# A change to a kernel

A Trainium2 kernel in raw Bass. Each change is traced through the code before it is run; then its result is given, and at the end why.

## The inputs

From the reference program:

~~~python
kernel_name = 'mk_adaln_attn_ffn_d2_seqx_r8_8de148'
~~~

The reference program's inputs, by name, type and shape:

~~~text
x: float32 [16, 128, 128]
cond_1024: float32 [16, 128]
L0_attn_key: float32 [256, 2, 128]
L0_attn_value: float32 [256, 2, 128]
L0_attn_in_proj_weight: float32 [384, 128]
L0_attn_out_weight: float32 [128, 128]
L0_cond2_weight_matrix: float32 [256, 128]
L0_cond2_W_proj: float32 [128, 128]
L0_cond2_b_proj: float32 [128]
L0_ffn_W_fc: float32 [512, 128]
L0_ffn_b_fc: float32 [512]
L0_ffn_A_fc: float32 [16, 128]
L0_ffn_B_fc: float32 [512, 16]
L0_ffn_W_proj: float32 [128, 512]
L0_ffn_b_proj: float32 [128]
L0_ffn_A_proj: float32 [16, 512]
L0_ffn_B_proj: float32 [128, 16]
L1_cond_Wx: float32 [128, 128]
L1_cond_Wh: float32 [128, 128]
L1_cond_b: float32 [128]
L1_attn_w_a: float32 [128, 128]
L1_attn_w_x: float32 [128, 128]
L1_attn_w_out: float32 [128, 64]
L1_attn_mat_v_real: float32 [64, 64]
L1_attn_mat_v_imag: float32 [64, 64]
L1_attn_last_hidden_real: float32 [64]
L1_attn_last_hidden_imag: float32 [64]
L1_cond2_Wxz: float32 [128, 128]
L1_cond2_bxz: float32 [128]
L1_cond2_Whz: float32 [128, 128]
L1_cond2_bhz: float32 [128]
L1_cond2_Wxr: float32 [128, 128]
L1_cond2_bxr: float32 [128]
L1_cond2_Whr: float32 [128, 128]
L1_cond2_bhr: float32 [128]
L1_cond2_Wxh: float32 [128, 128]
L1_cond2_bxh: float32 [128]
L1_cond2_Whh: float32 [128, 128]
L1_cond2_bhh: float32 [128]
L1_cond2_Whq: float32 [128, 128]
L1_cond2_bhq: float32 [128]
L1_ffn_Win: float32 [128, 64]
L1_ffn_bin_: float32 [64]
L1_ffn_W1: float32 [64, 16]
L1_ffn_b1: float32 [64, 16]
L1_ffn_W2: float32 [64, 16]
L1_ffn_b2: float32 [64]
L1_ffn_Wout: float32 [64, 128]
L1_ffn_bout: float32 [128]
~~~

## The kernel

This version passes the check below. Parts that the changes do not touch are left out, as marked.

~~~python
from contextlib import ExitStack
import numpy as np
import concourse.bass as bass
import concourse.mybir as mybir
F32 = mybir.dt.float32
F16 = mybir.dt.float16
BF16 = mybir.dt.bfloat16
I32 = mybir.dt.int32
ACT = mybir.ActivationFunctionType
ALU = mybir.AluOpType
AX = mybir.AxisListType
B, T, D = 16, 128, 128
TOK = B * T
NH, HD = 16, 8
F = 512
FB = F // 128
R = 16
NI = 64
NK = 8
CT = 8
CH = CT * B
NCH = T // CT
TILE = 512
NT = TOK // TILE
HB = B // 2
NEWTON_PER_CHUNK = 3
RSQRT_MAGIC = float(0x5f3759df)
RSQRT_STEPS = 3
QMAX = 127.0
ROUND = 12582912.0
def bc(ap, axis, n):
    v = ap.unsqueeze(axis)
    return v.to_broadcast(list(v.shape[:axis]) + [n] + list(v.shape[axis + 1:]))
def build(nc, d, out):
    with ExitStack() as ctx:
        def sb(name, shape, dt=F32):
            return ctx.enter_context(nc.sbuf_tensor(name, shape, dt))
        def sem(name):
            return ctx.enter_context(nc.semaphore(name))
        psum = ctx.enter_context(nc.psum_tensor("psum", [128, 8, 512], F32))
        bank = [psum[:, i, :] for i in range(8)]
        x_all = sb("x_all", [128, TOK])
        cond = sb("cond", [128, B])
        w_qkv = sb("w_qkv", [128, 3, 128])
        w_o = sb("w_o", [128, 128])
        ident = sb("ident", [128, 128])
        ones = sb("ones", [128, 128])
        kmask = sb("kmask", [128, 8])
        vmask = sb("vmask", [128, 8])
        rep_f = sb("rep_f", [128, CT, 128])
        rep = sb("rep", [128, CT, 128], BF16)
        c2_w = sb("c2_w", [128, 3, 128])
        c2_b = sb("c2_b", [128, 1])
        w_ff = sb("w_ff", [128, 2, F])
        a_ff = sb("a_ff", [R, 128 + F])
        b_ff = sb("b_ff", [R, F + 128])
        bias_ff = sb("bias_ff", [128, FB + 1])
# ... lines 58 to 62 left out
        a_t = sb("a_t", [128, 128])
        a_n = sb("a_n", [128, 128])
# ... lines 65 to 73 left out
        w2 = sb("w2", [128, NK])
        b2 = sb("b2", [64, 1])
        w_y = sb("w_y", [128, 128])
# ... lines 77 to 92 stand in the diff
        psumr = sb("psumr", [128, NH])
        prec = sb("prec", [128, NH])
        pt_par = sb("pt_par", [128, 2, 2, CH])
        attn = sb("attn", [128, NH, HD])
        attn_t = sb("attn_t", [128, CH])
        xx = sb("xx", [128, 2, 128])
        dd = sb("dd", [128, 128])
        two_i = sb("two_i", [128, 128])
        fro = sb("fro", [128, 4])
        wabs = sb("wabs", [128, 2, F])
        wq = sb("wq", [128, 2, F])
        wq2 = sb("wq2", [128, 2, F])
        wmax = sb("wmax", [128, 2])
        wrow = sb("wrow", [2, 128])
        wtop = sb("wtop", [2, 1])
        wdiag = sb("wdiag", [2, 2])
        wscale = sb("wscale", [128, 2])
        wrem = sb("wrem", [128, 3, 2])
        winv = sb("winv", [128, 2])
        w_eff = sb("w_eff", [128, 2, F])
        u_c2 = sb("u_c2", [128, B])
        u_pr = sb("u_pr", [128, B])
# ... lines 115 to 121 left out
        c_hi = sb("c_hi", [128, B], F16)
        c_lo = sb("c_lo", [128, B], F16)
# ... lines 124 to 156 left out
        hg = sb("hg", [128, 2, CT, B])
        hg_hi = sb("hg_hi", [128, B], F16)
        hg_lo = sb("hg_lo", [128, B], F16)
        y_g = sb("y_g", [128, 2 * CH])
        s_ff = sb("s_ff", [128, 2 * CH])
# ... lines 162 to 172 stand in the diff
             "s_psub", "s_exp", "s_psum", "s_prec", "s_pt", "s_ptb", "s_pv", "s_att", "s_attt", "s_attc", "s_o",
             "s_res"))
        (n_t, n_d, n_x, n_ev) = (sem(n) for n in ("n_t", "n_d", "n_x", "n_ev"))
        (f_lg, f_lgc, f_fc, f_ge, f_pr, f_x) = (sem(n) for n in ("f_lg", "f_lgc", "f_fc", "f_ge", "f_pr", "f_x"))
        (split_w, split_b, split_c, r_mm, r_h16, r_h, r_low) = (
            sem(n) for n in ("split_w", "split_b", "split_c", "r_mm", "r_h16", "r_h", "r_low"))
        (a_mm, a_cp, a_sq, a_mag, a_y, a_yy, a_myy, a_den, a_inv, a_root, a_fac, a_a4, a_xc, a_roll, a_xn, u_mm, u_cp, s_init, s_m, s_red, s_s,
         y_mm, x_1, v_inv, v_out) = (sem(n) for n in (
             "a_mm", "a_cp", "a_sq", "a_mag", "a_y", "a_yy", "a_myy", "a_den", "a_inv", "a_root", "a_fac", "a_a4", "a_xc", "a_roll", "a_xn",
             "u_mm", "u_cp", "s_init", "s_m", "s_red", "s_s", "y_mm", "x_1", "v_inv", "v_out"))
        (g_rmm, g_zmm, g_cmm, g_rs, g_zs, g_oz, g_hs, g_rh16, g_rh, g_rlo, g_zhs, g_ps, g_h16, g_h, g_hlo) = (
            sem(n) for n in ("g_rmm", "g_zmm", "g_cmm", "g_rs", "g_zs", "g_oz", "g_hs", "g_rh16", "g_rh", "g_rlo",
                             "g_zhs", "g_ps", "g_h16", "g_h", "g_hlo"))
        (y_pe, y_cp, i_mm, i_cp, q_re, q_mm, q_x, w2_set, o_mm, g_mm, g_cp, stored) = (sem(n) for n in (
            "y_pe", "y_cp", "i_mm", "i_cp", "q_re", "q_mm", "q_x", "w2_set", "o_mm", "g_mm", "g_cp", "stored"))
# ... lines 188 to 202 stand in the diff
                             (w_out2[:, :], "w_out2"), (v_ri[:, :, :], "v_ri"), (h0_ri[:, :], "h0_ri"),
                             (w_gx[:, :, :], "w_gx"), (b_in4[:, :, :], "b_in4"), (w_q[:, :], "w_q"),
                             (b_q[:, :], "b_q"), (w_in[:, :], "w_in"), (b_in[:, :], "b_in"), (w1[:, :], "w1"),
                             (b1[:, :], "b1"), (w2[:, :], "w2"), (b2[:, :], "b2"), (w_y[:, :], "w_y"),
                             (b_y[:, :], "b_y")):
                sp.dma_start(dst, d[src]).then_inc(ld_l1, 16)
            with sp.Fori(0, NCH // 2) as p:
                sp.wait_ge(q_x, p + 1)
# ... lines 211 to 217 stand in the diff
            pool.memset(q_par[:, :, :, :], 0.0).then_inc(zeros_set, 1)
            pool.memset(pt_par[:, :, :, :], 0.0).then_inc(zeros_set, 1)
            pool.memset(vinv_r[:, :], 0.0).then_inc(zeros_set, 1)
            pool.memset(g_out[:, :, :, :], 0.0).then_inc(zeros_set, 1)
            pool.memset(vinv_i[:, :], 0.0).then_inc(zeros_set, 1)
            pool.memset(s_end[:, :, :], 0.0).then_inc(zeros_set, 1)
            pool.wait_ge(ld_att, ATT_LOADS)
            pool.tensor_copy(rep[:, :, :], rep_f[:, :, :]).then_inc(rep_set, 1)
            pool.wait_ge(ld_rec, 16)
# ... lines 227 to 232 stand in the diff
                if i:
                    pool.wait_ge(w2_set, 1)
                pool.tensor_tensor(w2_d[half, :, :], bc(ident[half, half], 1, NK), bc(w2[half, :], 2, 64),
                                   ALU.mult).then_inc(w2_set, 1)
# ... lines 237 to 240 left out
            pool.tensor_tensor(b_r1[:, :, :], b_in4[:, :, :], b_s[:, 0, :, :], ALU.subtract).then_inc(split_b, 1)
# ... lines 242 to 244 left out
            pool.tensor_tensor(b_s[:, 2, :, :], b_r1[:, :, :], b_s[:, 1, :, :], ALU.subtract).then_inc(split_b, 1)
        ZEROS = 7
        FFN_AT = ({0: (1,), 1: (2,), 2: (3, 4), 3: (5, 6), 4: (7,)}, {5: (0,)})
        RELU_AT = ({0: (5,), 1: (6,), 3: (7,)}, {4: (0,), 5: (1, 2), 6: (3, 4)})
        def gate(w, par):
# ... lines 250 to 281 stand in the diff
            def newton_x(n):
# ... lines 283 to 351 stand in the diff
                    pe.wait_ge(f_lgc, t - 1)
                pe.matmul(bank[t % 2][:, :], c2_w[:, 2, :], x_all[:, TILE * t:TILE * t + TILE],
                          start=True, stop=True).then_inc(f_lg, 1)
                pe.wait_ge(f_lgc, t + 1)
                for k in range(FB):
                    if t >= 1:
                        pe.wait_ge(f_ge, FB * (t - 1) + k + 1)
                    pe.matmul(bank[2 + k][:, :], w_eff[:, 0, 128 * k:128 * k + 128], logits[:, t % 2, :],
# ... lines 360 to 362 left out
                for k in range(FB):
                    pe.wait_ge(f_ge, FB * t + k + 1)
                    mm = pe.matmul(bank[6][:, :], w_eff[:, 1, 128 * k:128 * k + 128], g_ff[:, t % 2, k, :],
                                   start=(k == 0), stop=(k == FB - 1))
# ... lines 367 to 369 left out
            for k in range(2):
                mm = pe.matmul(bank[7][:, 128 * k:128 * k + 128], v_ri[:, k, :], w_out2[0:64, :],
# ... lines 372 to 378 left out
            def bias(ps, w, first):
# ... lines 380 to 422 left out
            def tick(k, par, rnn, front, scan, gru, y_, ffn, pair):
                c1, c2, c3, c4 = k - 1, k - 2, k - 3, k - 4
                odd = 1 - par
                for j in range(CT):
# ... lines 427 to 494 left out
                    if front and j == 7:
                        pe.wait_ge(a_xn, c1 + 1)
                        pe.matmul(bank[4][:, 256:384], vinv_i[:, :], xc[:, odd, 0:2, 0:CT, :],
                                  start=False, stop=True).then_inc(u_mm, 1)
                    if j == 7 and rnn is True and not (isinstance(k, int) and k == NCH - 1):
                        pe.wait_ge(r_h16, CT * k + CT)
                        rnn_in(k + 1, odd)
            pe.wait_ge(v_inv, 4)
            rnn_in(0, 0)
# ... lines 504 to 540 stand in the diff
                    if t >= 2 and k == 0:
                        act.wait_ge(f_pr, t - 1)
                    act.activation(g_ff[:, t % 2, k, :], bank[2 + k][:, :], ACT.Gelu,
                                   bias=bias_ff[:, k:k + 1]).then_inc(f_ge, 1)
            act.wait_ge(ld_l1, L1_LOADS)
# ... lines 546 to 549 left out
            def tick(k, par, rnn, front, scan, gru, y_, ffn, pair):
                c1, c2, c3, c4 = k - 1, k - 2, k - 3, k - 4
                odd = 1 - par
                for j in range(CT):
                    cols = slice(B * j, B * j + B)
                    if gru:
# ... lines 556 to 560 left out
                        act.activation(g_omz[:, :], gate(1, odd)[:, cols], ACT.Sigmoid,
                                       scale=-1.0).then_inc(g_oz, 1)
# ... lines 563 to 568 left out
                    if ffn and par == 0 and j == 5:
                        act.wait_ge(g_mm, pair + 1)
                        act.activation(g_s[:, :], bank[7][0:64, 0:2 * CH], ACT.Identity,
                                       bias=b2[:, 0:1]).then_inc(g_cp, 1)
                    if front and j in (4, 5, 6):
                        square_step(c1, j - 4)
                    if front and j == 7:
# ... lines 576 to 582 left out
                        act.activation(xc[:, odd, 0, 1:CT + 1, :], xc[:, odd, 2, 1:CT + 1, :], ACT.Copy,
                                       scale=-1.0).then_inc(a_xn, 1)
# ... lines 585 to 592 left out
                    if y_ and j == 2:
                        act.wait_ge(y_pe, c4 + 1)
                        act.activation(y_g[:, CH * par:CH * par + CH], bank[6][:, CH * par:CH * par + CH],
                                       ACT.Identity, bias=b_q[:, 0:1]).then_inc(y_cp, 1)
                    if front and j == 7:
                        act.wait_ge(u_mm, c1 + 1)
                        u = bank[4][:, 256:384].rearrange("p (c n) -> p n c", c=2)
                        act.activation(u_first[:, :, :], u[:, 0:HB, :], ACT.Copy)
                        act.activation(m3[:, 0:NI - HB, :, 2], u[:, HB:NI, :], ACT.Copy).then_inc(u_cp, 1)
                    if ffn and par == 1 and j == 4:
                        act.wait_ge(i_mm, pair + 1)
                        act.activation(s_ff[:, :], bank[7][:, 256:512], ACT.Identity,
                                       bias=b_in[:, 0:1]).then_inc(i_cp, 1)
                        act.wait_ge(i_cp, pair + 1)
                    if ffn:
                        for kk in RELU_AT[par].get(j, ()):
                            act.activation(relu[:, kk, :], s_ff[:, :], ACT.Relu, bias=b1[:, kk:kk + 1],
                                           scale=w1[:, kk:kk + 1]).then_inc(q_re, 1)
# ... lines 611 to 657 stand in the diff
            dve.scalar_tensor_tensor(wrem[:, 1, :], wrem[:, 0, :], -QMAX - 1, top, ALU.mult, ALU.add).then_inc(s_div, 1)
            dve.wait_ge(s_div, 2)
# ... lines 660 to 695 stand in the diff
                                         ALU.mult, ALU.add).then_inc(n_d, 1)
# ... lines 697 to 758 stand in the diff
                    dve.wait_ge(f_fc, FB * (t - 1))
                dve.tensor_tensor(by_b(logits[:, t % 2, :]), by_b(bank[t % 2][:, :]), bc(u_pr[:, :], 1, TILE // B),
                                  ALU.add).then_inc(f_lgc, 1)
                dve.wait_ge(f_pr, t + 1)
                xt = x_all[:, TILE * t:TILE * t + TILE]
                dve.scalar_tensor_tensor(xt, bank[6][:, :], bias_ff[:, FB:FB + 1], xt,
                                         ALU.add, ALU.add).then_inc(f_x, 1)
            dve.wait_ge(zeros_set, ZEROS)
            dve.wait_ge(n_ev, NEWTON_PER_CHUNK * NCH)
            dve.tensor_copy(vinv_r[0:64, 0:64], xx[0:64, 1, 0:64]).then_inc(v_inv, 1)
            dve.tensor_copy(vinv_r[64:128, 64:128], xx[64:128, 1, 64:128]).then_inc(v_inv, 1)
            dve.tensor_copy(vinv_i[0:64, 0:64], xx[0:64, 1, 64:128]).then_inc(v_inv, 1)
            dve.tensor_scalar(vinv_i[64:128, 64:128], xx[64:128, 1, 0:64], -1.0, None, ALU.mult).then_inc(v_inv, 1)
            dve.wait_ge(ld_l1, L1_LOADS)
# ... lines 773 to 835 left out
            def tick(k, par, rnn, front, scan, gru, y_, ffn, pair):
                c1, c2, c3, c4 = k - 1, k - 2, k - 3, k - 4
                odd = 1 - par
                for j in range(CT):
# ... lines 840 to 883 left out
                    if scan and j == 5:
                        dve.wait_ge(y_mm, c2 + 1)
                        x1 = x_all[:, bass.ds(c2 * CH, CH)]
                        dve.tensor_tensor(x1, bank[6][:, 0:CH], x1, ALU.add).then_inc(x_1, 1)
                    if front and j in (4, 5, 6):
                        rsqrt_y(c1, j - 4)
                    if front and j == 4:
                        a_inverse(c1)
                    if front and j == 6:
                        scan_inputs(c1, odd)
                    if front and j == 7:
                        a_quads(c1)
                    if ffn and par == 0 and j == 6:
                        dve.wait_ge(q_mm, pair + 1)
                        at = bass.ds(pair * 2 * CH, 2 * CH)
# ... lines 899 to 904 stand in the diff
             5 <= k <= NCH + 4, (k - 5) // 2)
    for k in range(5):
        one(k)
    with eng.Fori(0, NCH // 2 - 3) as i:
        tick(2 * i + 5, 1, True, True, True, True, True, True, i)
        tick(2 * i + 6, 0, True, True, True, True, True, True, i)
    for k in range(NCH - 1, NCH + 5):
        one(k)
# ... lines 913 to 969 left out
~~~

## The check

Each version is built for the chip and then run in the instruction-level simulator with its race detector on. The run must end, and the outputs must be finite and agree with the reference within bounds. A version can fail by a data race, a semaphore race, a deadlock, NaN or inf, wrong values, a read of memory that it has not written, or a refusal by the build. The simulator fills memory that was never written with NaN and refuses most reads of bytes that still belong to an earlier tile.

## Change 1, to the kernel above

~~~diff
--- before.py
+++ after.py
@@ -77,16 +77,16 @@
         b_y = sb("b_y", [128, 1])
         prod = sb("prod", [128, NT, TILE])
         wts = sb("wts", [128, TOK])
-        smax = sb("smax", [128, TILE // B])
-        ssum = sb("ssum", [128, TILE // B])
-        srec = sb("srec", [128, TILE // B])
+        smax = sb("smax", [128, NT, TILE // B])
+        ssum = sb("ssum", [128, NT, TILE // B])
+        srec = sb("srec", [128, NT, TILE // B])
         qin = sb("qin", [128, 2, CH])
         q_par = sb("q_par", [128, 2, 2, CH])
         kbd = sb("kbd", [128, 2, CT, 8, 16])
         v_s = sb("v_s", [128, 2, 3, 128], BF16)
         v_r1 = sb("v_r1", [128, 128])
         v_r2 = sb("v_r2", [128, 128])
-        vbd = sb("vbd", [128, CT * 2, 8, 8])
+        vbd = sb("vbd", [128, 2, CT * 2, 8, 8])
         pmax = sb("pmax", [128, NH])
         pshift = sb("pshift", [128, NH, 16])
         probs = sb("probs", [128, NH, 16])
@@ -162,11 +162,15 @@
         relu = sb("relu", [128, NK, 2 * CH])
         w2_d = sb("w2_d", [128, NK, 64])
         g_s = sb("g_s", [64, 2 * CH])
-        ld_x, ld_att, ld_ff, ld_v, ld_rec, ld_l1 = (sem(n) for n in ("ld_x", "ld_att", "ld_ff", "ld_v", "ld_rec", "ld_l1"))
+        ld_w, ld_u, ld_x, ld_att, ld_ff, ld_v, ld_rec, ld_l1 = (
+            sem(n) for n in ("ld_w", "ld_u", "ld_x", "ld_att", "ld_ff", "ld_v", "ld_rec", "ld_l1"))
         zeros_set, rep_set, q_setup, h0_set, s_div = (sem(n) for n in ("zeros_set", "rep_set", "q_setup", "h0_set", "s_div"))
         (c_prod, c_sum, c_max, c_sub, c_exp, c_tot, c_rec, c_wts) = (
             sem(n) for n in ("c_prod", "c_sum", "c_max", "c_sub", "c_exp", "c_tot", "c_rec", "c_wts"))
-        (w_dve, w_pe, w_act) = (sem(n) for n in ("setup_dve", "setup_pe", "setup_act"))
+        (w_abs, w_max, w_row, w_top, w_diag, w_spread, w_scale, w_quot, w_err, w_lora, w_effs) = (sem(n) for n in (
+            "w_abs", "w_max", "w_row", "w_top", "w_diag", "w_spread", "w_scale", "w_quot", "w_err", "w_lora", "w_effs"))
+        (u_1, u_g, u_2, u_w, n_sq, n_fro, n_neg, n_sum, n_rec, n_x0) = (sem(n) for n in (
+            "u_1", "u_g", "u_2", "u_w", "n_sq", "n_fro", "n_neg", "n_sum", "n_rec", "n_x0"))
         (s_qin, s_qkv, s_qpar, s_kbd, s_v1, s_v2, s_vs, s_vrep, s_vbd, s_sc, s_pmax, s_psub, s_exp, s_psum, s_prec,
          s_pt, s_ptb, s_pv, s_att, s_attt, s_attc, s_o, s_res) = (sem(n) for n in (
              "s_qin", "s_qkv", "s_qpar", "s_kbd", "s_v1", "s_v2", "s_vs", "s_vrep", "s_vbd", "s_sc", "s_pmax",
@@ -188,15 +192,15 @@
         block = ctx.enter_context(nc.Block())
         @block.sync
         def _(sp):
-            sp.dma_start(x_all[:, :], d["x"]).then_inc(ld_x, 16)
-            sp.dma_start(cond[:, :], d["cond"]).then_inc(ld_x, 16)
-            for dst, src in ((w_qkv[:, :, :], "w_qkv"), (w_o[:, :], "w_o"), (ident[:, :], "ident"),
+            sp.dma_start(w_ff[:, :, :], d["w_ff"]).then_inc(ld_w, 16)
+            sp.dma_start(ident[:, :], d["ident"]).then_inc(ld_w, 16)
+            for t in range(NT):
+                at = slice(TILE * t, TILE * t + TILE)
+                sp.dma_start(x_all[:, at], d["x"][:, at]).then_inc(ld_x, 16)
+            for dst, src in ((w_qkv[:, :, :], "w_qkv"), (w_o[:, :], "w_o"),
                              (kmask[:, :], "kmask"), (vmask[:, :], "vmask"), (rep_f[:, :, :], "rep")):
                 sp.dma_start(dst, d[src]).then_inc(ld_att, 16)
-            for dst, src in ((a_t[:, :], "a_t"), (a_n[:, :], "a_n")):
-                sp.dma_start(dst, d[src]).then_inc(ld_v, 16)
-            for dst, src in ((w_ff[:, :, :], "w_ff"), (a_ff[:, :], "a_ff"), (b_ff[:, :], "b_ff"),
-                             (bias_ff[:, :], "bias_ff"), (c2_w[:, :, :], "c2_w"), (c2_b[:, :], "c2_b")):
+            for dst, src in ((a_ff[:, :], "a_ff"), (b_ff[:, :], "b_ff"), (bias_ff[:, :], "bias_ff")):
                 sp.dma_start(dst, d[src]).then_inc(ld_ff, 16)
             sp.dma_start(w_rec[:, :, :], d["w_rec"]).then_inc(ld_rec, 16)
             for dst, src in ((w_rnn[:, :], "w_rnn"), (w_ax[:, :, :], "w_ax"),
@@ -211,7 +215,7 @@
                 sp.dma_start(out[:, bass.ds(p * 2 * CH, 2 * CH)],
                              x_all[:, bass.ds(p * 2 * CH, 2 * CH)]).then_inc(stored, 16)
             sp.wait_ge(stored, 16 * (NCH // 2))
-        ATT_LOADS, FF_LOADS, V_LOADS, L1_LOADS = 16 * 6, 16 * 6, 16 * 2, 16 * 17
+        W_LOADS, U_LOADS, ATT_LOADS, FF_LOADS, V_LOADS, L1_LOADS = 16 * 2, 16 * 3, 16 * 5, 16 * 3, 16 * 2, 16 * 17
         @block.gpsimd
         def _(pool):
             pool.memset(ones[:, :], 1.0).then_inc(zeros_set, 1)
@@ -227,6 +231,7 @@
             pool.tensor_copy(w_hi[:, :, :], w_rec[:, :, :]).then_inc(split_w, 1)
             pool.wait_ge(split_w, 1)
             pool.tensor_tensor(w_lo[:, :, :], w_rec[:, :, :], w_hi[:, :, :], ALU.subtract).then_inc(split_w, 1)
+            pool.wait_ge(ld_w, W_LOADS)
             pool.wait_ge(ld_l1, L1_LOADS)
             pool.wait_ge(split_w, 2)
             for i, half in enumerate((slice(0, 64), slice(64, 128))):
@@ -250,32 +255,32 @@
             return bank[2 * par + w % 2][:, CH * (w // 2):CH * (w // 2) + CH]
         @block.tensor
         def _(pe):
-            pe.wait_ge(zeros_set, ZEROS)
-            pe.wait_ge(w_dve, 2)
-            pe.matmul(bank[7][:, 0:1], ones[:, :], fro[:, 0:1], start=True, stop=True).then_inc(w_pe, 1)
+            pe.wait_ge(zeros_set, 1)
+            pe.wait_ge(ld_w, W_LOADS)
+            pe.wait_ge(w_max, 1)
+            pe.matmul(bank[6][0:2, 0:128], wmax[:, :], ident[:, :], start=True, stop=True).then_inc(w_row, 1)
+            pe.wait_ge(w_diag, 1)
+            pe.matmul(bank[6][:, 128:130], ones[0:2, :], wdiag[:, :], start=True, stop=True).then_inc(w_spread, 1)
+            pe.wait_ge(ld_u, U_LOADS)
+            pe.matmul(bank[5][:, 0:B], c2_w[:, 0, :], cond[:, :], start=True, stop=True).then_inc(u_1, 1)
+            pe.wait_ge(u_g, 1)
+            pe.matmul(bank[5][:, B:2 * B], c2_w[:, 1, :], u_c2[:, :], start=True, stop=True).then_inc(u_2, 1)
+            pe.wait_ge(n_fro, 1)
+            pe.matmul(bank[7][:, 0:1], ones[:, :], fro[:, 0:1], start=True, stop=True).then_inc(n_sum, 1)
             for t in range(NT):
                 pe.wait_ge(c_prod, t + 1)
-                if t >= 2:
-                    pe.wait_ge(c_sub, t - 1)
-                pe.matmul(bank[t % 2][:, :], ones[:, :], prod[:, t, :], start=True, stop=True).then_inc(c_sum, 1)
-            pe.wait_ge(ld_att, ATT_LOADS)
-            pe.wait_ge(w_dve, 7)
-            pe.matmul(bank[6][0:2, 0:128], wmax[:, :], ident[:, :], start=True, stop=True).then_inc(w_pe, 1)
-            pe.wait_ge(w_dve, 9)
-            pe.matmul(bank[6][:, 128:130], ones[0:2, :], wdiag[:, :], start=True, stop=True).then_inc(w_pe, 1)
-            pe.wait_ge(ld_ff, FF_LOADS)
-            pe.matmul(bank[4][:, :], a_ff[:, 0:128], b_ff[:, 0:F], start=True, stop=True).then_inc(w_pe, 1)
-            for k in range(FB):
-                mm = pe.matmul(bank[5][:, 128 * k:128 * k + 128], a_ff[:, 128 + 128 * k:256 + 128 * k],
-                               b_ff[:, F:F + 128], start=True, stop=True)
-            mm.then_inc(w_pe, 1)
-            pe.matmul(bank[3][:, 0:B], c2_w[:, 0, :], cond[:, :], start=True, stop=True).then_inc(w_pe, 1)
-            pe.wait_ge(w_act, 1)
-            pe.matmul(bank[3][:, 16:16 + B], c2_w[:, 1, :], u_c2[:, :], start=True, stop=True).then_inc(w_pe, 1)
-            pe.wait_ge(w_dve, 17)
+                pe.matmul(bank[t][:, :], ones[:, :], prod[:, t, :], start=True, stop=True).then_inc(c_sum, 1)
+            def low_rank():
+                pe.wait_ge(ld_ff, FF_LOADS)
+                pe.wait_ge(c_sub, 2)
+                pe.matmul(bank[0][:, :], a_ff[:, 0:128], b_ff[:, 0:F], start=True, stop=True)
+                for k in range(FB):
+                    mm = pe.matmul(bank[1][:, 128 * k:128 * k + 128], a_ff[:, 128 + 128 * k:256 + 128 * k],
+                                   b_ff[:, F:F + 128], start=True, stop=True)
+                mm.then_inc(w_lora, 1)
             def newton_t(n):
                 if isinstance(n, int) and n == 0:
-                    pe.wait_ge(w_dve, 6)
+                    pe.wait_ge(n_x0, 1)
                 else:
                     pe.wait_ge(n_ev, n)
                 pe.matmul(bank[7][:, 0:128], a_t[:, :], xx[:, 0, :], start=True, stop=True).then_inc(n_t, 1)
@@ -283,69 +288,83 @@
                 pe.wait_ge(n_d, n + 1)
                 pe.matmul(bank[7][:, 128:256], xx[:, 1, :], dd[:, :], start=True, stop=True)
                 pe.matmul(bank[7][:, 256:384], dd[:, :], xx[:, 1, :], start=True, stop=True).then_inc(n_x, 1)
-            def qkv(c, par, first):
+            def qkv(c, par):
                 pe.wait_ge(s_qin, c + 1)
-                if not first:
+                if not (isinstance(c, int) and c == 0):
+                    pe.wait_ge(s_kbd, c)
                     pe.wait_ge(s_vs, c)
                 pe.matmul(bank[4][:, 0:128], w_qkv[:, 0, :], qin[:, par, :], start=True, stop=True)
                 pe.matmul(bank[4][:, 128:256], w_qkv[:, 1, :], qin[:, par, :], start=True, stop=True)
                 pe.matmul(bank[4][:, 256:384], qin[:, par, :], w_qkv[:, 2, :],
                           start=True, stop=True).then_inc(s_qkv, 1)
-            def attention(c, par, last):
-                n = NEWTON_PER_CHUNK * c
-                pe.wait_ge(s_vs, c + 1)
-                for g in range(4):
-                    for o in range(2):
-                        pos = 2 * g + o
+            def attention(c, par, front, back, ahead, ahead2):
+                n, odd, b = NEWTON_PER_CHUNK * c, 1 - par, c - 1
+                if front:
+                    pe.wait_ge(s_qpar, 2 * c + 2)
+                    pe.wait_ge(s_kbd, c + 1)
+                    if back:
+                        pe.wait_ge(s_psub, c)
+                    for g in range(4):
+                        for h in range(2):
+                            for o in range(2):
+                                mm = pe.matmul(psum[32 * g:32 * g + 32, 2 + h, 0:128],
+                                               q_par[64 * h:64 * h + 64, par, o, 32 * g:32 * g + 32],
+                                               kbd[64 * h:64 * h + 64, par, 2 * g + o, :, :],
+                                               start=(o == 0), stop=(o == 1))
+                    mm.then_inc(s_sc, 1)
+                if back:
+                    pe.wait_ge(s_exp, c)
+                    for h in range(2):
+                        mm = pe.transpose(bank[5][:, 128 * h:128 * h + 128], probs[:, 8 * h:8 * h + 8, :], ident[:, :])
+                    mm.then_inc(s_pt, 1)
+                    newton_x(n - 1)
+                if front:
+                    pe.wait_ge(s_vs, c + 1)
+                    if back:
+                        pe.wait_ge(s_vbd, 2 * c)
+                    for pos in range(CT):
                         for part in range(3):
                             mm = pe.matmul(bank[pos // 4][:, 128 * (pos % 4):128 * (pos % 4) + 128],
                                            rep[:, pos, :], v_s[:, par, part, :],
                                            start=(part == 0), stop=(part == 2))
-                mm.then_inc(s_vrep, 1)
-                pe.wait_ge(s_qpar, 2 * c + 2)
-                pe.wait_ge(s_kbd, c + 1)
-                newton_t(n)
-                for g in range(4):
-                    for h in range(2):
-                        for o in range(2):
-                            mm = pe.matmul(psum[32 * g:32 * g + 32, 2 + h, 0:128],
-                                           q_par[64 * h:64 * h + 64, par, o, 32 * g:32 * g + 32],
-                                           kbd[64 * h:64 * h + 64, par, 2 * g + o, :, :],
-                                           start=(o == 0), stop=(o == 1))
-                mm.then_inc(s_sc, 1)
-                newton_x(n)
-                if not last:
-                    qkv(c + 1, 1 - par, False)
-                newton_t(n + 1)
-                pe.wait_ge(s_exp, c + 1)
-                for h in range(2):
-                    mm = pe.transpose(bank[5][:, 128 * h:128 * h + 128], probs[:, 8 * h:8 * h + 8, :], ident[:, :])
-                mm.then_inc(s_pt, 1)
-                newton_x(n + 1)
-                pe.wait_ge(s_ptb, 2 * c + 2)
-                pe.wait_ge(s_vbd, 2 * c + 2)
-                for g in range(4):
-                    for h in range(2):
-                        for o in range(2):
-                            mm = pe.matmul(bank[6][32 * g:32 * g + 32, 64 * h:64 * h + 64],
-                                           pt_par[:, o, h, 32 * g:32 * g + 32], vbd[:, 2 * (2 * g + o) + h, :, :],
-                                           start=(o == 0), stop=(o == 1))
-                mm.then_inc(s_pv, 1)
-                newton_t(n + 2)
-                pe.wait_ge(s_att, c + 1)
-                pe.transpose(bank[6][:, 128:256], attn[:, :, :], ident[:, :]).then_inc(s_attt, 1)
-                newton_x(n + 2)
-                pe.wait_ge(s_attc, c + 1)
-                pe.matmul(bank[6][:, 256:384], w_o[:, :], attn_t[:, :], start=True, stop=True).then_inc(s_o, 1)
+                    mm.then_inc(s_vrep, 1)
+                    newton_t(n)
+                if ahead:
+                    qkv(c + 1, odd)
+                if front:
+                    newton_x(n)
+                if back:
+                    pe.wait_ge(s_ptb, 2 * c)
+                    pe.wait_ge(s_vbd, 2 * c)
+                    for g in range(4):
+                        for h in range(2):
+                            for o in range(2):
+                                mm = pe.matmul(bank[6][32 * g:32 * g + 32, 64 * h:64 * h + 64],
+                                               pt_par[:, o, h, 32 * g:32 * g + 32],
+                                               vbd[:, odd, 2 * (2 * g + o) + h, :, :],
+                                               start=(o == 0), stop=(o == 1))
+                    mm.then_inc(s_pv, 1)
+                if front:
+                    newton_t(n + 1)
+                if back:
+                    pe.wait_ge(s_att, c)
+                    pe.transpose(bank[6][:, 128:256], attn[:, :, :], ident[:, :]).then_inc(s_attt, 1)
+                if front:
+                    newton_x(n + 1)
+                if back:
+                    pe.wait_ge(s_attc, c)
+                    pe.matmul(bank[6][:, 256:384], w_o[:, :], attn_t[:, :], start=True, stop=True).then_inc(s_o, 1)
+                if front:
+                    newton_t(n + 2)
+            pe.wait_ge(ld_att, ATT_LOADS)
+            qkv(0, 0)
+            low_rank()
+            pe.wait_ge(zeros_set, ZEROS)
             pe.wait_ge(rep_set, 1)
-            qkv(0, 0, True)
-            attention(0, 0, False)
-            attention(1, 1, False)
-            with pe.Fori(1, NCH // 2 - 1) as i:
-                attention(2 * i, 0, False)
-                attention(2 * i + 1, 1, False)
-            attention(NCH - 2, 0, False)
-            attention(NCH - 1, 1, True)
+            pe.wait_ge(c_sub, NT)
+            pe.wait_ge(w_effs, 2)
+            pe.wait_ge(u_w, 1)
+            run_attention(pe, attention)
             pe.wait_ge(s_res, NCH)
             for t in range(NT):
                 if t >= 2:
@@ -504,37 +523,66 @@
             run_ticks(pe, tick)
         @block.scalar
         def _(act):
+            for dst, src in ((cond[:, :], "cond"), (c2_w[:, :, :], "c2_w"), (c2_b[:, :], "c2_b")):
+                act.dma_start(dst, d[src]).then_inc(ld_u, 16)
+            for dst, src in ((a_t[:, :], "a_t"), (a_n[:, :], "a_n")):
+                act.dma_start(dst, d[src]).then_inc(ld_v, 16)
+            act.wait_ge(ld_w, W_LOADS)
+            act.activation(wabs[:, :, :], w_ff[:, :, :], ACT.Abs).then_inc(w_abs, 1)
+            act.wait_ge(ld_u, U_LOADS)
+            act.wait_ge(u_1, 1)
+            act.activation(u_c2[:, :], bank[5][:, 0:B], ACT.Gelu, bias=c2_b[:, 0:1]).then_inc(u_g, 1)
             for t in range(NT):
                 act.wait_ge(c_sub, t + 1)
                 act.activation(wts[:, TILE * t:TILE * t + TILE], prod[:, t, :], ACT.Exp,
                                scale=float(D) ** -0.5).then_inc(c_exp, 1)
-            act.wait_ge(w_pe, 6)
-            act.activation(u_c2[:, :], bank[3][:, 0:B], ACT.Gelu, bias=c2_b[:, 0:1]).then_inc(w_act, 1)
             def newton_ev(n):
                 act.wait_ge(n_x, n + 1)
                 act.activation(xx[:, :, :], bank[7][:, 128:384], ACT.Copy).then_inc(n_ev, 1)
-            def attention(c, par, last):
-                n = NEWTON_PER_CHUNK * c
-                newton_ev(n)
-                act.wait_ge(s_psub, c + 1)
-                act.activation(probs[:, :, :], pshift[:, :, :], ACT.Exp, scale=HD ** -0.5).then_inc(s_exp, 1)
-                act.wait_ge(s_pt, c + 1)
+            def qkv_parts(c, par):
+                act.wait_ge(s_qkv, c + 1)
                 for o in range(2):
-                    src = bank[5][:, 0:256].rearrange("p (h g o s) -> p h g o s", h=2, g=4, o=2)[:, :, :, o, :]
-                    dst = pt_par[:, o, :, :].rearrange("p h (g o s) -> p h g o s", g=4, o=2)[:, :, :, o, :]
-                    act.activation(dst, src, ACT.Copy).then_inc(s_ptb, 1)
-                newton_ev(n + 1)
-                act.wait_ge(s_attt, c + 1)
-                act.activation(attn_t[:, :], bank[6][:, 128:256], ACT.Copy).then_inc(s_attc, 1)
-                newton_ev(n + 2)
+                    src = bank[4][:, 0:CH].rearrange("p (g o s) -> p g o s", g=4, o=2)[:, :, o, :]
+                    dst = q_par[:, par, o, :].rearrange("p (g o s) -> p g o s", g=4, o=2)[:, :, o, :]
+                    act.activation(dst, src, ACT.Copy).then_inc(s_qpar, 1)
+            def k_heads(c, par, heads):
+                for h in heads:
+                    op = act.activation(kbd[:, par, :, h, :], bank[4][:, 128:256].rearrange("p (o s) -> p o s", o=CT),
+                                        ACT.Copy, scale=kmask[:, h:h + 1])
+                    if h == 7:
+                        op.then_inc(s_kbd, 1)
+            def attention(c, par, front, back, ahead, ahead2):
+                n, odd = NEWTON_PER_CHUNK * c, 1 - par
+                if back:
+                    act.wait_ge(s_pt, c)
+                    for o in range(2):
+                        src = bank[5][:, 0:256].rearrange("p (h g o s) -> p h g o s", h=2, g=4, o=2)[:, :, :, o, :]
+                        dst = pt_par[:, o, :, :].rearrange("p h (g o s) -> p h g o s", g=4, o=2)[:, :, :, o, :]
+                        act.activation(dst, src, ACT.Copy).then_inc(s_ptb, 1)
+                    newton_ev(n - 1)
+                if front:
+                    act.wait_ge(s_psub, c + 1)
+                    if back:
+                        act.wait_ge(s_psum, c)
+                    act.activation(probs[:, :, :], pshift[:, :, :], ACT.Exp, scale=HD ** -0.5).then_inc(s_exp, 1)
+                if ahead:
+                    qkv_parts(c + 1, odd)
+                if front:
+                    newton_ev(n)
+                if ahead:
+                    k_heads(c + 1, odd, range(5))
+                if back:
+                    act.wait_ge(s_attt, c)
+                    act.activation(attn_t[:, :], bank[6][:, 128:256], ACT.Copy).then_inc(s_attc, 1)
+                if front:
+                    newton_ev(n + 1)
+                if ahead:
+                    k_heads(c + 1, odd, range(5, 8))
             act.wait_ge(zeros_set, ZEROS)
-            attention(0, 0, False)
-            attention(1, 1, False)
-            with act.Fori(1, NCH // 2 - 1) as i:
-                attention(2 * i, 0, False)
-                attention(2 * i + 1, 1, False)
-            attention(NCH - 2, 0, False)
-            attention(NCH - 1, 1, True)
+            act.wait_ge(ld_att, ATT_LOADS)
+            qkv_parts(0, 0)
+            k_heads(0, 0, range(8))
+            run_attention(act, attention)
             for t in range(NT):
                 for k in range(FB):
                     act.wait_ge(f_fc, FB * t + k + 1)
@@ -611,47 +659,14 @@
             run_ticks(act, tick)
         @block.vector
         def _(dve):
-            dve.wait_ge(ld_v, V_LOADS)
-            dve.tensor_tensor(dd[:, :], a_n[:, :], a_n[:, :], ALU.mult).then_inc(w_dve, 1)
-            dve.wait_ge(w_dve, 1)
-            dve.tensor_reduce(fro[:, 0:1], dd[:, :], AX.X, ALU.add).then_inc(w_dve, 1)
-            dve.tensor_scalar(a_n[0:64, 64:128], a_n[0:64, 64:128], -1.0, None, ALU.mult).then_inc(w_dve, 1)
-            dve.tensor_scalar(a_t[64:128, 0:64], a_t[64:128, 0:64], -1.0, None, ALU.mult).then_inc(w_dve, 1)
-            dve.wait_ge(ld_x, 32)
-            def by_b(ap):
-                return ap.rearrange("p (t b) -> p t b", b=B)
-            for t in range(NT):
-                dve.tensor_tensor(by_b(prod[:, t, :]), by_b(x_all[:, TILE * t:TILE * t + TILE]),
-                                  bc(cond[:, :], 1, TILE // B), ALU.mult).then_inc(c_prod, 1)
-            dve.wait_ge(w_pe, 1)
-            dve.reciprocal(fro[:, 1:2], bank[7][:, 0:1]).then_inc(w_dve, 1)
-            dve.wait_ge(w_dve, 5)
-            dve.tensor_scalar(xx[:, 0, :], a_t[:, :], fro[:, 1:2], 2.0, ALU.mult, ALU.mult)
-            dve.tensor_scalar(xx[:, 1, :], a_n[:, :], fro[:, 1:2], 2.0, ALU.mult, ALU.mult).then_inc(w_dve, 1)
-            for t in range(NT):
-                dve.wait_ge(c_sum, t + 1)
-                dve.tensor_reduce(smax[:, :], by_b(bank[t % 2][:, :]), AX.X, ALU.max).then_inc(c_max, 1)
-                dve.wait_ge(c_max, t + 1)
-                dve.tensor_tensor(by_b(prod[:, t, :]), by_b(bank[t % 2][:, :]), bc(smax[:, :], 2, B),
-                                  ALU.subtract).then_inc(c_sub, 1)
-                dve.wait_ge(c_exp, t + 1)
-                wt = wts[:, TILE * t:TILE * t + TILE]
-                dve.tensor_reduce(ssum[:, :], by_b(wt), AX.X, ALU.add).then_inc(c_tot, 1)
-                dve.wait_ge(c_tot, t + 1)
-                dve.reciprocal(srec[:, :], ssum[:, :]).then_inc(c_rec, 1)
-                dve.wait_ge(c_rec, t + 1)
-                dve.tensor_tensor(by_b(wt), by_b(wt), bc(srec[:, :], 2, B), ALU.mult).then_inc(c_wts, 1)
-            dve.wait_ge(ld_ff, FF_LOADS)
-            dve.wait_ge(zeros_set, ZEROS)
-            dve.scalar_tensor_tensor(wabs[:, :, :], w_ff[:, :, :], -1.0, w_ff[:, :, :],
-                                     ALU.mult, ALU.max).then_inc(q_setup, 1)
-            dve.wait_ge(q_setup, 1)
-            dve.tensor_reduce(wmax[:, :], wabs[:, :, :], AX.X, ALU.max).then_inc(w_dve, 1)
-            dve.wait_ge(w_pe, 2)
-            dve.tensor_reduce(wtop[:, :], bank[6][0:2, 0:128], AX.X, ALU.max).then_inc(w_dve, 1)
-            dve.wait_ge(w_dve, 8)
-            dve.tensor_scalar(wdiag[:, :], ident[0:2, 0:2], wtop[:, 0:1], None, ALU.mult).then_inc(w_dve, 1)
-            dve.wait_ge(w_pe, 3)
+            dve.wait_ge(w_abs, 1)
+            dve.wait_ge(ld_w, W_LOADS)
+            dve.tensor_reduce(wmax[:, :], wabs[:, :, :], AX.X, ALU.max).then_inc(w_max, 1)
+            dve.wait_ge(w_row, 1)
+            dve.tensor_reduce(wtop[:, :], bank[6][0:2, 0:128], AX.X, ALU.max).then_inc(w_top, 1)
+            dve.wait_ge(w_top, 1)
+            dve.tensor_scalar(wdiag[:, :], ident[0:2, 0:2], wtop[:, 0:1], None, ALU.mult).then_inc(w_diag, 1)
+            dve.wait_ge(w_spread, 1)
             top = bank[6][:, 128:130]
             dve.tensor_scalar(wrem[:, 0, :], top, 1.0 / QMAX, None, ALU.mult).then_inc(s_div, 1)
             dve.wait_ge(s_div, 1)
@@ -660,36 +675,46 @@
             dve.tensor_tensor(wrem[:, 2, :], wrem[:, 1, :], wrem[:, 0, :], ALU.add).then_inc(s_div, 1)
             dve.wait_ge(s_div, 3)
             dve.scalar_tensor_tensor(wscale[:, :], wrem[:, 2, :], 1.0 / QMAX, wrem[:, 0, :],
-                                     ALU.mult, ALU.add).then_inc(w_dve, 1)
-            dve.wait_ge(w_dve, 10)
+                                     ALU.mult, ALU.add).then_inc(w_scale, 1)
+            dve.wait_ge(w_scale, 1)
             dve.reciprocal(winv[:, :], wscale[:, :]).then_inc(s_div, 1)
             dve.wait_ge(s_div, 4)
             for k in range(2):
-                dve.tensor_scalar(wq[:, k, :], w_ff[:, k, :], winv[:, k:k + 1], None,
-                                  ALU.mult).then_inc(w_dve, 1)
-            dve.wait_ge(w_dve, 12)
+                dve.tensor_scalar(wq[:, k, :], w_ff[:, k, :], winv[:, k:k + 1], None, ALU.mult).then_inc(w_quot, 1)
+            dve.wait_ge(w_quot, 2)
             dve.tensor_scalar(wq2[:, :, :], wq[:, :, :], ROUND, ROUND, ALU.add, ALU.subtract).then_inc(q_setup, 1)
+            dve.wait_ge(q_setup, 1)
+            dve.tensor_scalar(wq[:, :, :], wq2[:, :, :], -QMAX - 1, QMAX, ALU.max, ALU.min).then_inc(q_setup, 1)
             dve.wait_ge(q_setup, 2)
-            dve.tensor_scalar(wq[:, :, :], wq2[:, :, :], -QMAX - 1, QMAX, ALU.max, ALU.min).then_inc(q_setup, 1)
-            dve.wait_ge(q_setup, 3)
             for k in range(2):
                 dve.scalar_tensor_tensor(wq2[:, k, :], wq[:, k, :], wscale[:, k:k + 1], w_ff[:, k, :],
-                                         ALU.mult, ALU.subtract).then_inc(w_dve, 1)
-            dve.wait_ge(w_dve, 14)
-            dve.tensor_tensor(wq[:, :, :], w_ff[:, :, :], wq2[:, :, :], ALU.add).then_inc(q_setup, 1)
-            dve.wait_ge(q_setup, 4)
-            dve.wait_ge(w_pe, 5)
-            for k in range(2):
-                dve.scalar_tensor_tensor(w_eff[:, k, :], bank[4 + k][:, :], 2.0, wq[:, k, :],
-                                         ALU.mult, ALU.add).then_inc(w_dve, 1)
-            dve.wait_ge(w_pe, 7)
-            dve.tensor_copy(u_pr[:, :], bank[3][:, 16:16 + B]).then_inc(w_dve, 1)
-            dve.tensor_copy(c_hi[:, :], cond[:, :]).then_inc(split_c, 1)
-            dve.wait_ge(split_c, 1)
-            dve.tensor_tensor(c_lo[:, :], cond[:, :], c_hi[:, :], ALU.subtract).then_inc(split_c, 1)
-            dve.tensor_scalar(two_i[:, :], ident[:, :], 2.0, None, ALU.mult).then_inc(q_setup, 1)
-            dve.wait_ge(q_setup, 5)
-            dve.wait_ge(c_wts, NT)
+                                         ALU.mult, ALU.subtract).then_inc(w_err, 1)
+            dve.wait_ge(ld_v, V_LOADS)
+            dve.tensor_tensor(dd[:, :], a_n[:, :], a_n[:, :], ALU.mult).then_inc(n_sq, 1)
+            dve.wait_ge(n_sq, 1)
+            dve.tensor_reduce(fro[:, 0:1], dd[:, :], AX.X, ALU.add).then_inc(n_fro, 1)
+            dve.tensor_scalar(a_n[0:64, 64:128], a_n[0:64, 64:128], -1.0, None, ALU.mult).then_inc(n_neg, 1)
+            dve.tensor_scalar(a_t[64:128, 0:64], a_t[64:128, 0:64], -1.0, None, ALU.mult).then_inc(n_neg, 1)
+            def by_b(ap):
+                return ap.rearrange("p (t b) -> p t b", b=B)
+            def cond_prod(t):
+                dve.wait_ge(ld_x, 16 * (t + 1))
+                dve.tensor_tensor(by_b(prod[:, t, :]), by_b(x_all[:, TILE * t:TILE * t + TILE]),
+                                  bc(cond[:, :], 1, TILE // B), ALU.mult).then_inc(c_prod, 1)
+            def cond_shift(t):
+                dve.wait_ge(c_sum, t + 1)
+                dve.tensor_reduce(smax[:, t, :], by_b(bank[t][:, :]), AX.X, ALU.max).then_inc(c_max, 1)
+                dve.wait_ge(c_max, t + 1)
+                dve.tensor_tensor(by_b(prod[:, t, :]), by_b(bank[t][:, :]), bc(smax[:, t, :], 2, B),
+                                  ALU.subtract).then_inc(c_sub, 1)
+            def cond_norm(t):
+                dve.wait_ge(c_exp, t + 1)
+                wt = by_b(wts[:, TILE * t:TILE * t + TILE])
+                dve.tensor_reduce(ssum[:, t, :], wt, AX.X, ALU.add).then_inc(c_tot, 1)
+                dve.wait_ge(c_tot, t + 1)
+                dve.reciprocal(srec[:, t, :], ssum[:, t, :]).then_inc(c_rec, 1)
+                dve.wait_ge(c_rec, t + 1)
+                dve.tensor_tensor(wt, wt, bc(srec[:, t, :], 2, B), ALU.mult).then_inc(c_wts, 1)
             def newton_d(n):
                 dve.wait_ge(n_t, n + 1)
                 dve.scalar_tensor_tensor(dd[:, :], bank[7][:, 0:128], -1.0, two_i[:, :],
@@ -697,62 +722,102 @@
             def q_in(c, par):
                 dve.tensor_tensor(qin[:, par, :], x_all[:, bass.ds(c * CH, CH)], wts[:, bass.ds(c * CH, CH)],
                                   ALU.mult).then_inc(s_qin, 1)
-            def kv(c, par):
+            def v_parts(c, par):
+                v = bank[4][:, 256:384]
                 dve.wait_ge(s_qkv, c + 1)
-                for o in range(2):
-                    src = bank[4][:, 0:CH].rearrange("p (g o s) -> p g o s", g=4, o=2)[:, :, o, :]
-                    dst = q_par[:, par, o, :].rearrange("p (g o s) -> p g o s", g=4, o=2)[:, :, o, :]
-                    dve.tensor_copy(dst, src).then_inc(s_qpar, 1)
-                v = bank[4][:, 256:384]
+                dve.wait_ge(s_kbd, c + 1)
                 dve.tensor_copy(v_s[:, par, 0, :], v).then_inc(s_v1, 1)
                 dve.wait_ge(s_v1, 2 * c + 1)
                 dve.tensor_tensor(v_r1[:, :], v, v_s[:, par, 0, :], ALU.subtract).then_inc(s_v1, 1)
-                dve.tensor_tensor(kbd[:, par, :, :, :], bc(bank[4][:, 128:256].rearrange("p (o s) -> p o s", o=CT), 2, 8),
-                                  bc(bc(kmask[:, :], 1, CT), 3, 16), ALU.mult).then_inc(s_kbd, 1)
                 dve.wait_ge(s_v1, 2 * c + 2)
                 dve.tensor_copy(v_s[:, par, 1, :], v_r1[:, :]).then_inc(s_v2, 1)
                 dve.wait_ge(s_v2, c + 1)
                 dve.tensor_tensor(v_s[:, par, 2, :], v_r1[:, :], v_s[:, par, 1, :], ALU.subtract).then_inc(s_vs, 1)
-            def attention(c, par, last):
-                n = NEWTON_PER_CHUNK * c
-                if not last:
-                    q_in(c + 1, 1 - par)
-                dve.wait_ge(s_vrep, c + 1)
-                for k in range(2):
-                    dve.tensor_tensor(vbd[:, 8 * k:8 * k + 8, :, :],
-                                      bank[k][:, :].rearrange("p (o h e) -> p o h e", o=8, h=8),
-                                      bc(bc(vmask[:, :], 1, 8), 3, 8), ALU.mult).then_inc(s_vbd, 1)
-                newton_d(n)
-                dve.wait_ge(s_sc, c + 1)
-                sc = psum[:, 2:4, 0:128].rearrange("p k (h t) -> p k h t", h=8)
-                dve.tensor_reduce(pmax[:, :].rearrange("p (k h) -> p k h", k=2), sc, AX.X, ALU.max).then_inc(s_pmax, 1)
-                dve.wait_ge(s_pmax, c + 1)
-                dve.tensor_tensor(pshift[:, :, :].rearrange("p (k h) t -> p k h t", k=2), sc,
-                                  bc(pmax[:, :].rearrange("p (k h) -> p k h", k=2), 3, 16), ALU.subtract).then_inc(s_psub, 1)
-                if not last:
-                    kv(c + 1, 1 - par)
-                newton_d(n + 1)
-                dve.wait_ge(s_exp, c + 1)
-                dve.tensor_reduce(psumr[:, :], probs[:, :, :], AX.X, ALU.add).then_inc(s_psum, 1)
-                dve.wait_ge(s_psum, c + 1)
-                dve.reciprocal(prec[:, :], psumr[:, :]).then_inc(s_prec, 1)
-                dve.wait_ge(s_prec, c + 1)
-                dve.wait_ge(s_pv, c + 1)
-                dve.tensor_tensor(attn[:, :, :], bank[6][:, 0:128].rearrange("p (h e) -> p h e", h=NH),
-                                  bc(prec[:, :], 2, HD), ALU.mult).then_inc(s_att, 1)
-                newton_d(n + 2)
-                dve.wait_ge(s_o, c + 1)
-                xc_ = x_all[:, bass.ds(c * CH, CH)]
-                dve.tensor_tensor(xc_, bank[6][:, 256:384], xc_, ALU.add).then_inc(s_res, 1)
+            def attention(c, par, front, back, ahead, ahead2):
+                n, odd = NEWTON_PER_CHUNK * c, 1 - par
+                if back:
+                    dve.wait_ge(s_exp, c)
+                    dve.tensor_reduce(psumr[:, :], probs[:, :, :], AX.X, ALU.add).then_inc(s_psum, 1)
+                if front:
+                    dve.wait_ge(s_sc, c + 1)
+                    sc = psum[:, 2:4, 0:128].rearrange("p k (h t) -> p k h t", h=8)
+                    dve.tensor_reduce(pmax[:, :].rearrange("p (k h) -> p k h", k=2), sc, AX.X, ALU.max).then_inc(s_pmax, 1)
+                if back:
+                    dve.wait_ge(s_psum, c)
+                    dve.reciprocal(prec[:, :], psumr[:, :]).then_inc(s_prec, 1)
+                if front:
+                    dve.wait_ge(s_pmax, c + 1)
+                    dve.tensor_tensor(pshift[:, :, :].rearrange("p (k h) t -> p k h t", k=2), sc,
+                                      bc(pmax[:, :].rearrange("p (k h) -> p k h", k=2), 3, 16),
+                                      ALU.subtract).then_inc(s_psub, 1)
+                    newton_d(n)
+                    dve.wait_ge(s_vrep, c + 1)
+                    for k in range(2):
+                        if k and back:
+                            dve.wait_ge(s_prec, c)
+                            dve.wait_ge(s_pv, c)
+                            dve.tensor_tensor(attn[:, :, :], bank[6][:, 0:128].rearrange("p (h e) -> p h e", h=NH),
+                                              bc(prec[:, :], 2, HD), ALU.mult).then_inc(s_att, 1)
+                        dve.tensor_tensor(vbd[:, par, 8 * k:8 * k + 8, :, :],
+                                          bank[k][:, :].rearrange("p (o h e) -> p o h e", o=8, h=8),
+                                          bc(bc(vmask[:, :], 1, 8), 3, 8), ALU.mult).then_inc(s_vbd, 1)
+                elif back:
+                    dve.wait_ge(s_prec, c)
+                    dve.wait_ge(s_pv, c)
+                    dve.tensor_tensor(attn[:, :, :], bank[6][:, 0:128].rearrange("p (h e) -> p h e", h=NH),
+                                      bc(prec[:, :], 2, HD), ALU.mult).then_inc(s_att, 1)
+                if front:
+                    newton_d(n + 1)
+                if ahead2:
+                    q_in(c + 2, par)
+                if back:
+                    dve.wait_ge(s_o, c)
+                    xc_ = x_all[:, bass.ds((c - 1) * CH, CH)]
+                    dve.tensor_tensor(xc_, bank[6][:, 256:384], xc_, ALU.add).then_inc(s_res, 1)
+                if front:
+                    newton_d(n + 2)
+                if ahead:
+                    v_parts(c + 1, odd)
+            dve.wait_ge(ld_u, U_LOADS)
+            cond_prod(0)
+            dve.wait_ge(n_sum, 1)
+            dve.reciprocal(fro[:, 1:2], bank[7][:, 0:1]).then_inc(n_rec, 1)
+            cond_prod(1)
+            cond_shift(0)
+            cond_prod(2)
+            cond_shift(1)
+            dve.wait_ge(n_rec, 1)
+            dve.wait_ge(n_neg, 2)
+            dve.tensor_scalar(xx[:, 0, :], a_t[:, :], fro[:, 1:2], 2.0, ALU.mult, ALU.mult)
+            dve.tensor_scalar(xx[:, 1, :], a_n[:, :], fro[:, 1:2], 2.0, ALU.mult, ALU.mult).then_inc(n_x0, 1)
+            cond_norm(0)
+            dve.wait_ge(c_wts, 1)
             q_in(0, 0)
-            kv(0, 0)
-            attention(0, 0, False)
-            attention(1, 1, False)
-            with dve.Fori(1, NCH // 2 - 1) as i:
-                attention(2 * i, 0, False)
-                attention(2 * i + 1, 1, False)
-            attention(NCH - 2, 0, False)
-            attention(NCH - 1, 1, True)
+            cond_prod(3)
+            q_in(1, 1)
+            cond_shift(2)
+            cond_norm(1)
+            cond_shift(3)
+            cond_norm(2)
+            cond_norm(3)
+            dve.wait_ge(ld_att, ATT_LOADS)
+            dve.wait_ge(zeros_set, ZEROS)
+            v_parts(0, 0)
+            dve.wait_ge(w_err, 2)
+            dve.tensor_tensor(wq[:, :, :], w_ff[:, :, :], wq2[:, :, :], ALU.add).then_inc(q_setup, 1)
+            dve.tensor_scalar(two_i[:, :], ident[:, :], 2.0, None, ALU.mult).then_inc(q_setup, 1)
+            dve.wait_ge(u_2, 1)
+            dve.tensor_copy(u_pr[:, :], bank[5][:, B:2 * B]).then_inc(u_w, 1)
+            dve.tensor_copy(c_hi[:, :], cond[:, :]).then_inc(split_c, 1)
+            dve.wait_ge(split_c, 1)
+            dve.tensor_tensor(c_lo[:, :], cond[:, :], c_hi[:, :], ALU.subtract).then_inc(split_c, 1)
+            dve.wait_ge(q_setup, 4)
+            dve.wait_ge(w_lora, 1)
+            for k in range(2):
+                dve.scalar_tensor_tensor(w_eff[:, k, :], bank[k][:, :], 2.0, wq[:, k, :],
+                                         ALU.mult, ALU.add).then_inc(w_effs, 1)
+            dve.wait_ge(c_wts, NT)
+            run_attention(dve, attention)
             for t in range(NT):
                 dve.wait_ge(f_lg, t + 1)
                 if t >= 2:
@@ -899,6 +964,15 @@
                         dve.scalar_tensor_tensor(x_all[:, at], bank[7][:, 256:512], b_y[:, 0:1], x_all[:, at],
                                                  ALU.add, ALU.add).then_inc(q_x, 1)
             run_ticks(dve, tick)
+def run_attention(eng, attention):
+    def one(c):
+        attention(c, c % 2, c < NCH, c >= 1, c + 1 < NCH, c + 2 < NCH)
+    one(0)
+    with eng.Fori(0, NCH // 2 - 2) as i:
+        attention(2 * i + 1, 1, True, True, True, True)
+        attention(2 * i + 2, 0, True, True, True, True)
+    for c in range(NCH - 3, NCH + 1):
+        one(c)
 def run_ticks(eng, tick):
     def one(k):
         tick(k, k % 2, k < NCH, 1 <= k <= NCH, 2 <= k <= NCH + 1, 3 <= k <= NCH + 2, 4 <= k <= NCH + 3,
~~~

### Trace

1. Hunks in order.
 - Buffers: `smax`, `ssum`, `srec` gain an NT dim, `vbd` gains a parity.
 - Semaphores: `ld_w`, `ld_u`, the `w_*`, `u_*` and `n_*` names replace `w_dve`, `w_pe`, `w_act`.
 - Sync: `w_ff` and `ident` go first on `ld_w`. `x` is cut into four DMAs, all on `ld_x`. `cond`, `c2_*`, `a_t`, `a_n` leave the queue.
 - Constants: new totals. Pool: waits `ld_w`.
 - PE: setup reordered, `bank[t]` per tile, `low_rank` in banks 0/1, attention skewed by one chunk.
 - ACT: issues five DMAs, does Abs, and takes q and k parts.
 - DVE: setup reordered, `v_parts`, skewed attention.
 - `run_attention` is new.

2. Load totals. `ld_w` has 2 DMAs (32), `ld_u` 3 (48), `ld_att` w_qkv, w_o, kmask, vmask, rep = 5 (80), `ld_ff` 3 (48), `ld_v` 2 (32). Each of these waits asks for the full total, so whichever DMA finishes first, the wait passes only after all have landed.

3. `ld_x`. SP issues four DMAs with no wait between them: `sp.dma_start(x_all[:, at], d["x"][:, at]).then_inc(ld_x, 16)`. DVE waits `dve.wait_ge(ld_x, 16 * (t + 1))`, so 16, 32, 48, 64. Is 16 proof that tile 0 has landed? The Trainium skill, on DMA bandwidth and descriptors, says a DMA's 16 is a count of engines that finish independently, completion is not FIFO per issuing engine, and two DMAs in flight sharing one semaphore let a wait for 16·(k+1) pass before DMA k has landed. Concretely: tile 0 has posted 15, tile 1 has posted 1, the value is 16, and `cond_prod(0)` reads `x_all[:, 0:512]` with one engine's partitions missing. The old text waited 32 for two DMAs, which was the total. Does another wait cover it? Before `cond_prod(0)` DVE waits `w_abs`, `ld_w`, `w_row`, `w_spread`, `ld_v`, `ld_u` and increments of its own; none comes from an x DMA. `ld_w` was issued earlier and orders nothing later. Only t = 3 (64) is the total. The waits for 16, 32 and 48 can each be met by different increments. This stays open as a fault.

4. `zeros_set` wait of 1 on PE for `ones`. That memset is Pool's first, and the others follow on one in-order queue, one increment each; 7 increments match ZEROS. The producing memset carries the increment.

5. Setup deadlock check. ACT: Abs gives `w_abs`; DVE `w_max`; PE `w_row`; DVE `w_top`, `w_diag`; PE `w_spread`, then `u_1`; ACT `u_g`; PE `u_2`, then `n_fro`. DVE reaches `n_fro` after the quantisation, which needs only `w_spread`. Then `n_sum` comes back for the reciprocal. PE takes `c_prod` 1..4: `cond_prod(3)` sits after `q_in(0, 0)`, which needs `c_exp` 1, from `c_sub` 1, from `c_sum` 1. PE need not reach `qkv(0, 0)` for that. `v_parts(0, 0)` needs `s_kbd` 1; ACT gets there after `c_sub` 4, given by `cond_shift(3)` earlier on DVE. No cycle.

6. Setup banks. `low_rank` writes banks 0/1 after `c_sub` 2, whose DVE reads of those banks precede the increments. Banks 2/3 get scores after `c_sub` NT, and `w_effs` 2 protects 0/1 before `s_vrep`. Bank 5: ACT reads 0:16, `u_g` gates PE's next write, `u_w` gates the attention transposes. Bank 6's `top` is read before `w_scale`, long before the first PV matmul.

7. Setup operands. `q_setup` reaches 1, 2, then 3 and 4 (`wq` add, `two_i`), and the wait for 4 matches. `q_in(1, 1)` reads columns 128..255 of `wts`, inside tile 0, after `c_wts` 1. `n_neg` 2 precedes the xx seeds.

8. Attention, c = 0: PE scores need `s_qpar` 2 and `s_kbd` 1; then vrep, `newton_t(0)`, `qkv(1)`, which waits `s_qin` 2, `s_kbd` 1, `s_vs` 1: all already given. ACT: exp, `qkv_parts(1)` on `s_qkv` 2, `newton_ev(0)`. DVE: pmax, psub, `newton_d(0)`, vbd, `newton_d(1)`, `q_in(2, 0)`, `newton_d(2)`, `v_parts(1)`. Everything advances.

9. Attention, middle c = 5 (n = 15): PE scores, `s_pt` 5 after `s_exp` 5, `newton_x(14)` needs `n_d` 15, given at the end of DVE's c = 4. `s_vs` 6 comes from `v_parts(5)` there too. DVE puts attn between the two vbd halves; PV 4 needs `s_ptb` 10 and `s_vbd` 10, both available. `newton_t(17)` needs `n_ev` 17, from ACT after `s_attc` 5. `v_parts(6)` needs `s_kbd` 7, given by heads 5..7. No cycle.

10. Reuse at c = 5. Bank 4: `qkv(c+1)` waits for ACT's last k head and DVE's `s_vs`; DVE reads v only after `s_kbd`, so ACT and DVE never share the bank in time. `kbd[odd]`: the last reader was scores 4, and ACT has passed `s_psub` 6, behind `s_sc` 6. `vbd` parity: PV of chunk c-2 precedes `s_vrep` c+1 on PE. Bank 6: residual 4 on DVE precedes `newton_d(17)`, whose `n_d` PE needs before the next PV. `probs` is rewritten after `s_psum` and `s_pt`; `pshift` after `s_exp`.

11. Last trips: Fori(0, 6) gives c = 1..12, then 13..16. At 16 only back runs: `newton_x(47)`, `newton_ev(47)`, residual 15, so `n_ev` = 48 and `s_res` = 16 match their waits.

12. Space: vbd adds 4096 B, the three sums 1152 B per partition; the total cannot be formed from the printed lines. ACT writing fp32 with a [128,1] scale from SBUF, reading PSUM, is legal.

13. Weighing: the reordered setup and skewed loop hold. The one fault is the early `ld_x` waits, the first at `cond_prod(0)`. It is visible statically, since wait values 16, 32, 48 are ambiguous among four unordered DMAs. It would be reported as a semaphore race, less probably as a data race on `x_all`; a detector treating one queue as FIFO would let it pass.

Verdict before the run: it fails with a semaphore race (chance of passing: 22 in 100).

### Result

The version failed with a semaphore race.

~~~text
SemaphoreRace: DVE (I-4016) waits for semaphore $102 ld_x >= 16, which can be met by SP (I-54) (incremented it to 16) and also by SP (I-57) (incremented it to 64): on hardware the wait may pass after either.
~~~

## Trying a fix

Step 3 found this fault. The message's DVE I-4016 waiting for ld_x >= 16 is tile 0's wait in `cond_prod`; SP's I-54 and I-57 are likely the first and last of the four x DMAs. Each tile needs its own semaphore, which keeps the loads overlapped.

~~~diff
--- before.py
+++ after.py
@@ -163,6 +163,7 @@
         w2_d = sb("w2_d", [128, NK, 64])
         g_s = sb("g_s", [64, 2 * CH])
-        ld_w, ld_u, ld_x, ld_att, ld_ff, ld_v, ld_rec, ld_l1 = (
-            sem(n) for n in ("ld_w", "ld_u", "ld_x", "ld_att", "ld_ff", "ld_v", "ld_rec", "ld_l1"))
+        ld_w, ld_u, ld_att, ld_ff, ld_v, ld_rec, ld_l1 = (
+            sem(n) for n in ("ld_w", "ld_u", "ld_att", "ld_ff", "ld_v", "ld_rec", "ld_l1"))
+        ld_x = [sem("ld_x%d" % t) for t in range(NT)]
         zeros_set, rep_set, q_setup, h0_set, s_div = (sem(n) for n in ("zeros_set", "rep_set", "q_setup", "h0_set", "s_div"))
         (c_prod, c_sum, c_max, c_sub, c_exp, c_tot, c_rec, c_wts) = (
@@ -197,5 +198,5 @@
             for t in range(NT):
                 at = slice(TILE * t, TILE * t + TILE)
-                sp.dma_start(x_all[:, at], d["x"][:, at]).then_inc(ld_x, 16)
+                sp.dma_start(x_all[:, at], d["x"][:, at]).then_inc(ld_x[t], 16)
             for dst, src in ((w_qkv[:, :, :], "w_qkv"), (w_o[:, :], "w_o"),
                              (kmask[:, :], "kmask"), (vmask[:, :], "vmask"), (rep_f[:, :, :], "rep")):
@@ -699,5 +700,5 @@
                 return ap.rearrange("p (t b) -> p t b", b=B)
             def cond_prod(t):
-                dve.wait_ge(ld_x, 16 * (t + 1))
+                dve.wait_ge(ld_x[t], 16)
                 dve.tensor_tensor(by_b(prod[:, t, :]), by_b(x_all[:, TILE * t:TILE * t + TILE]),
                                   bc(cond[:, :], 1, TILE // B), ALU.mult).then_inc(c_prod, 1)
~~~

Each x semaphore now receives one DMA's 16 and nothing else, so the wait for 16 can be met only by that tile's complete load. Three semaphores are added to 134 printed ones; with `ld_x` at $102 the last would be near $237, below 256. A left-out line that still uses `ld_x` as one semaphore would break, which is unlikely. The reordered setup or the skewed attention may hold a fault that this message hid, though the trace found none. Chance of passing: 81 in 100.

The patched version passed the check.

The pass confirms that a semaphore per tile cures the fault: each wait is now the whole count of one DMA. No added wait serialises the loads, so the early start on tile 0 stays, at the cost of three semaphores. The patched version was not run on a chip. The message's 16 and 64 bear out the try's reading of I-54 and I-57: four DMAs add 16 each, so these are the first and the last. The try's "needs" is too strict: a wait for the total of 64 before tile 0 would also be sound, but it would hold tile 0 back until all four tiles have landed.

## Why change 1 failed

The rule is on the Trainium skill's DMA page: while several DMAs in flight share a semaphore, only their full count proves that their data has landed. A later tile's increments are ordered neither after the wait nor after the increments it counts. Before change 1, x was one DMA, and the wait for 32 was the total of x and cond. A chip could be harmed too: the page reports stale partitions in this pattern on trn2.

The trace in hindsight. The verdict before the run was right, and step 3 decided it. The result shows that the checker does not treat one queue's DMAs as completing in order, which settles the doubt in step 13. The failing run does not itself confirm the skewed attention loop of steps 8 to 11. The patched version keeps that loop and the reordered setup as change 1 wrote them, and its pass shows that both hold in the simulator. It also closes the space sum that step 12 left open: the larger buffers fit.

To carry over. When one load is split into several DMAs in flight, check every wait below their common total. Such a wait does not prove that its piece has landed. Give the piece its own semaphore, wait for the total, or issue the later DMAs only after the wait has passed.
